# A change to a kernel

A Trainium2 kernel in raw Bass. Each change is traced through the code before it is run; then its result is given, and at the end why.

## The inputs

From the reference program:

~~~python
kernel_name = 'mk_prb_d1_jaxref_r4_5d60d1'
~~~

The reference program's inputs, by name, type and shape:

~~~text
L0_attn_x: float32 [2, 4096, 512]
L0_attn_W_to_kv: float32 [128, 512]
L0_attn_W_compress: float32 [64, 128]
L0_attn_ln_gamma: float32 [64]
L0_attn_ln_beta: float32 [64]
L0_attn_W_q_comp: float32 [64, 64]
L0_attn_W_kv_comp: float32 [128, 64]
L0_attn_W_comp2lat: float32 [128, 64]
L0_attn_W_out_res: float32 [512, 128]
L0_attn_b_out_res: float32 [512]
L0_ffn_router_w: float32 [16, 512]
L0_ffn_gate_w: float32 [16, 512, 256]
L0_ffn_up_w: float32 [16, 512, 256]
L0_ffn_down_w: float32 [16, 256, 512]
L0_ffn_shared_gate_w: float32 [512, 512]
L0_ffn_shared_up_w: float32 [512, 512]
L0_ffn_shared_down_w: float32 [512, 512]
~~~

## The kernel

This version passes the check below. Parts that the changes do not touch are left out, as marked.

~~~python
from contextlib import ExitStack
import math
import numpy as np
import concourse.bass as bass
from concourse import mybir
F32 = mybir.dt.float32
F32R = mybir.dt.float32r
BF16 = mybir.dt.bfloat16
I32 = mybir.dt.int32
ALU = mybir.AluOpType
ACT = mybir.ActivationFunctionType
AX = mybir.AxisListType
P = 128
B, T, D = 2, 4096, 512
N = B * T
E, FE, FS = 16, 256, 512
C = 64
LAT = 128
GT = 4
GROUP = GT * P
NG = N // GROUP
KD = D // P
FC = FS // P
RT = P
AHEAD = 6
NRT = 2 * N // RT + E
TILES = NRT - 1
REGION = 2 * N
LIST = E * REGION + RT
LN_EPS = 1e-5
QB = T // GROUP
BIG = 3.0e38
# ... lines 33 to 39 stand in the diff
    terms = [t for (sh, sl), (mh, ml) in pairs for t in ((sh, mh), (sh, ml), (sl, mh))]
    for i, (w, m) in enumerate(terms):
        mm = pe.matmul(dst, w, m, start=(first and i == 0), stop=(last and i == len(terms) - 1))
    return mm
def after(eng, sem, value):
    if isinstance(value, int) and value <= 0:
        return
    eng.wait_ge(sem, value)
def hold(eng, gate):
    eng.sem_inc(gate, 1)
def build(nc, x, w_kv, w_compT, gamma, beta, w_qk, w_qk_swap, w_vT, w_c2l, w_outT, b_out, routerT,
          gate_w, up_w, down_w, sh_gate, sh_up, sh_down, rope, ident_in, tri_in, route_in, upto_in, token_in, tile_p_in, fold_in, out):
    q_d = nc.dram_tensor("q_scratch", (C, N), F32, kind="Internal").ap()
    k_d = nc.dram_tensor("k_scratch", (C, N), F32, kind="Internal").ap()
    v_d = nc.dram_tensor("v_scratch", (NG, P, GT * C), F32, kind="Internal").ap()
    base_d = nc.dram_tensor("base_scratch", (N, D), F32, kind="Internal").ap()
    ew_d = nc.dram_tensor("expert_parts", (E, P, 2, 2, EH), F32, kind="Internal").ap()
    xn_d = nc.dram_tensor("xn_scratch", (N, D), F32, kind="Internal").ap()
    list_d = nc.dram_tensor("token_list", (LIST, 2), I32, kind="Internal").ap()
    max_d = nc.dram_tensor("row_maxima", (NG * GT, P), F32, kind="Internal").ap()
    parts_d = nc.dram_tensor("expert_rows", (2 * N, D), F32, kind="Internal").ap()
    with ExitStack() as ctx:
        keep = lambda name, shape, dt: ctx.enter_context(nc.sbuf_tensor(name, shape, dt))
        ident = keep("ident", [P, P], F32)
        table = keep("table", [1, 2, NRT], I32)
        upto_tiles = keep("upto_tiles", [1, E], I32)
        ids_all = keep("ids_all", [P, NRT], I32)
        rows_all = keep("rows_all", [P, NRT], I32)
        w_tiles = keep("w_tiles", [P, NRT], F32)
        floor = nc.sbuf_base
        keep("shared_space", [P, 4 * 2 * EH + AHEAD * D], F32)
        def placed(name, shape, dt, words):
            return nc.alloc_sbuf_tensor_at(name, shape, dt, offset=floor + 4 * words)
        w = placed("w", [P, 2, 2, 2, EH], F32R, 0)
        rows = placed("rows", [P, AHEAD, D], F32, 8 * EH)
        sems = lambda name, count: [ctx.enter_context(nc.semaphore(f"{name}{i}")) for i in range(count)]
        rows_in, base_in = sems("rows_in", AHEAD), sems("base_in", 4)
        w_in, st_base, stored = sems("w_in", 2), sems("st_base", 2), sems("rstored", 2)
        prepare(nc, x, w_kv, w_compT, gamma, beta, w_qk, w_qk_swap, w_vT, b_out, routerT, sh_gate, sh_up,
                sh_down, rope, ident_in, tri_in, route_in, upto_in, token_in, tile_p_in, q_d, k_d, v_d, base_d, xn_d, list_d,
                ident, table, upto_tiles, ids_all, rows_all, w_tiles, ew_d, gate_w, up_w, down_w, w, rows, rows_in, w_in, st_base, placed)
# ... lines 81 to 89 left out
        routed(nc, res, ew_d, xn_d, parts_d, ident, table, upto_tiles, ids_all, rows_all, w_tiles, q_d, k_d, v_d, max_d,
               khl, kh1, vhl, mop, queries, masks, w_kv, w_c2l, w_outT, tri_in, w_vT, gamma, beta, fold_in,
               w, rows, rows_in, w_in, stored, st_base, base_d, base, base_in)
        attend(nc, q_d, max_d, base_d, parts_d, out, ident, khl, kh1, vhl, mop, queries, masks, stored, base, base_in, placed)
def prepare(nc, x, w_kv, w_compT, gamma, beta, w_qk, w_qk_swap, w_vT, b_out, routerT, sh_gate, sh_up,
            sh_down, rope, ident_in, tri_in, route_in, upto_in, token_in, tile_p_in, q_d, k_d, v_d, base_d, xn_d, list_d,
            ident, table, upto_tiles, ids_all, rows_all, w_tiles, ew_d, gate_w, up_w, down_w, w, rows, rows_in, w_in, st_base, placed):
    ctx = ExitStack()
    with ctx:
        sb = lambda name, shape, dt=F32: ctx.enter_context(nc.sbuf_tensor(name, shape, dt))
        ps = lambda name: ctx.enter_context(nc.psum_tensor(name, [P, 512], F32))
        sem = lambda name: ctx.enter_context(nc.semaphore(name))
# ... lines 102 to 106 left out
        gam = sb("gam", [P, 1]); bet = sb("bet", [P, 1]); bias = sb("bias", [P, D])
# ... lines 108 to 121 left out
        zeros = value(xT[1][1][:, :, :]).rearrange("p k t -> p (k t)")[:, 0:2 * LIST // P // 3]
# ... lines 123 to 127 left out
        lc = sb("lc", [P, GT, C + E]); cn = sb("cn", [P, GT, 2, C]); lT = sb("lT", [C + E, GROUP])
# ... lines 129 to 137 left out
        vs = [sb(f"vs_{i}", [P, GT, C]) for i in range(2)]
# ... lines 139 to 148 left out
        setup, wc_done, wc_ev = sem("setup"), sem("wc_done"), sem("wc_ev")
# ... lines 150 to 155 left out
        qkv_done, qk_done, v_done, slot_done = sem("qkv_done"), sem("qk_done"), sem("v_done"), sem("slot_done")
# ... lines 157 to 169 left out
        loads = [(ident[:, :], ident_in), (ht[:, :], w_kv), (wcT[:, :], w_compT),
# ... lines 171 to 173 left out
                 *((gam[h:h + C, :], gamma) for h in (0, C)), *((bet[h:h + C, :], beta) for h in (0, C)),
# ... lines 175 to 205 left out
        def _(sp):
# ... lines 207 to 217 left out
            def first():
# ... lines 219 to 226 left out
                sp.wait_ge(setup, 1)
# ... lines 228 to 238 left out
            def store_ew(n, c):
# ... lines 240 to 242 left out
                for a in range(2):
                    sp.dma_start(dst[:, a, c, :], value(ewp[a][:, :])).then_inc(ew_st, 16)
# ... lines 245 to 269 left out
            def store_qkv(n, q):
                sp.wait_ge(qk_done, n + 1)
                sp.wait_ge(v_done, n + 1)
# ... lines 273 to 277 left out
                sp.dma_start(vdst, vs[q][:, :, :].rearrange("p j c -> p (j c)")).then_inc(st_qkv[q], 16)
            def first_expert():
# ... lines 280 to 285 left out
                for a in range(2):
                    for c in range(2):
                        sp.dma_start(value(w[:, 1, a, c, :]), ew_d[0][:, a, c, :]).then_inc(w_in[0], 16)
            run(sp, first, step)
        @block.tensor
        def _(pe):
# ... lines 292 to 306 left out
            def shared_down(s, j, ks=(0, FC)):
# ... lines 308 to 310 left out
                mm = parts(pe, gb[j][:, :], [([a[:, k, j * P:(j + 1) * P] for a in h], [a[:, k, :] for a in wdp])
                                             for k in range(*ks)], first=(ks[0] == 0), last=(ks[1] == FC))
                if ks[1] == FC:
                    mm.then_inc(d_done, 1)
            def turn(n, j):
# ... lines 316 to 321 left out
                for k in range(KD):
                    mm = pe.transpose(tb[1 - j % 2][:, k * P:(k + 1) * P], xn4[:, j, k * P:(k + 1) * P], ident[:, :])
# ... lines 324 to 331 left out
            def logits_back(n):
                pe.wait_ge(lT_ev, n + 1)
                after(pe, qk_done, n)
                for j in range(GT):
                    mm = pe.transpose(nb[:, j * (C + E):(j + 1) * (C + E)], lT[:, j * P:(j + 1) * P], ident[0:C + E, 0:C + E])
                mm.then_inc(lback_done, 1)
            def turn_c(n):
                pe.wait_ge(cn_done, n + 1)
                hold(pe, pe_gate)
                for j in range(GT):
                    mm = pe.transpose(nb[:, j * P:(j + 1) * P], cn[:, j, :, :].rearrange("p a c -> p (a c)"), ident[:, :])
# ... lines 343 to 360 left out
            def turn_tiles():
                pe.wait_ge(idx_done, 1)
                for c in range(2):
                    mm = pe.transpose(lb[0:1, c * HT:(c + 1) * HT], spot[0:HT, 0, c:c + 1], ident[0:HT, 0:HT])
                mm.then_inc(te_done, 1)
            def turn_numbers():
                pe.wait_ge(lf_done, 1)
                for c in range(2):
                    pe.transpose(nb[:, c * HT:(c + 1) * HT], listf[0:HT, c, :], ident[0:HT, 0:HT])
                    mm = pe.transpose(nb[:, NRT + c * HT:NRT + (c + 1) * HT], listed[0:HT, c, :, 1].bitcast(F32), ident[0:HT, 0:HT])
# ... lines 371 to 438 left out
        def _(act):
# ... lines 440 to 460 left out
            def state_high(n):
                act.wait_ge(cT_done, n + 1)
                after(act, qkv_done, n)
                act.activation(chs[:, :], nb[:, :], ACT.Identity, scale=gam[:, 0:1], bias=bet[:, 0:1]).then_inc(ch_hi, 1)
# ... lines 465 to 523 left out
        def _(dve):
# ... lines 525 to 537 left out
            def norm(n, q):
# ... lines 539 to 541 left out
                for j in range(GT):
                    i = dve.tensor_scalar(xn4[:, j, :], x4[q][:, j, :], mvx[:, j, 0:1], rsx[:, j:j + 1],
                                          ALU.subtract, ALU.mult)
# ... lines 545 to 557 left out
            def choose(n):
# ... lines 559 to 561 left out
                for c in range(2):
# ... lines 563 to 574 left out
                    if c == 0:
                        dve.scalar_tensor_tensor(out=rest[:, :, :], in0=oh[:, 0, :, :], scalar=-BIG, in1=lg,
                                                 op0=ALU.mult, op1=ALU.add).then_inc(chain, 1)
                        linked(n, 8)
            def mask_and_gap(n, q):
                after(dve, pos_done, n)
                dve.tensor_tensor(mask[:, :, :], oh[:, 0, :, :], oh[:, 1, :, :], ALU.add).then_inc(mask_done, 1)
                after(dve, w_done, n - 1)
                dve.tensor_tensor(gap[q][:, :], top[:, 1, :], top[:, 0, :], ALU.subtract).then_inc(gap_done, 1)
            def normed(n):
                dve.wait_ge(rsc_done, n + 1)
                for j in range(GT):
                    i = dve.tensor_scalar(cn[:, j, :, :], lc[:, j, 0:C].unsqueeze(1).broadcast_to([P, 2, C]),
                                          mvc[:, j, 0:1], rsc[:, j:j + 1], ALU.subtract, ALU.mult)
                i.then_inc(cn_done, 1)
            def scaled(n):
                dve.wait_ge(ch_hi, n + 1)
                dve.tensor_scalar(chf[:, :], nb[:, :], gam[:, 0:1], bet[:, 0:1], ALU.mult, ALU.add).then_inc(chain, 1)
            def state_low(n):
                linked(n, 14)
                dve.tensor_tensor(chs[C:P, :], chf[C:P, :], value(chs[C:P, :]), ALU.subtract).then_inc(ch_done, 1)
            def slots(n, q):
                dve.wait_ge(pos_done, n + 1)
                dve.tensor_tensor(pb[:, :, :], lb[:, 0:GT * E].rearrange("p (j e) -> p j e", e=E),
                                  carry[:, :].unsqueeze(1).broadcast_to([P, GT, E]), ALU.add).then_inc(chain, 1)
                linked(n, 15)
                dve.tensor_tensor(carry[:, :], lb[:, GT * E:(GT + 1) * E], carry[:, :], ALU.add).then_inc(pos_ev, 1)
                for c in range(2):
                    i = dve.tensor_tensor(pk[:, c, :, :], oh[:, c, :, :], pb[:, :, :], ALU.mult)
                i.then_inc(chain, 1)
                linked(n, 16)
                for c in range(2):
                    i = dve.tensor_reduce(slotf[:, :, c], pk[:, c, :, :], AX.X, ALU.add)
                i.then_inc(chain, 1)
                linked(n, 17)
                after(dve, scattered[q], times(n, q) * 8)
                at = slice(n * GT, (n + 1) * GT) if isinstance(n, int) else bass.ds(n * GT, GT)
                dve.tensor_copy(tok[q][:, :, :, 0], token[:, at, :])
                dve.tensor_copy(slot[q][:, :, :], slotf[:, :, :]).then_inc(slot_done, 1)
            def roped(n, q):
                dve.wait_ge(qkv_done, n + 1)
                dve.wait_ge(cs_in[q], times(n, q) + 16)
                dve.tensor_tensor(t1[:, :], nb[:, :], cs[q][:, 0, :], ALU.mult)
# ... lines 618 to 624 stand in the diff
                t = 4 * s + f
                dve.wait_ge(sg_done, t + 1)
                after(dve, h_done, t)
                dve.tensor_tensor(ht[:, :], gb[2 * (f % 2) + 1][:, :], sg[f % 2][:, :], ALU.mult).then_inc(ht_done, 1)
            def hidden_low(s, f):
                dve.wait_ge(hh_done, 4 * s + f + 1)
                dve.tensor_tensor(h[1][:, f, :], ht[:, :], value(h[0][:, f, :]), ALU.subtract).then_inc(h_done, 1)
            def turned_low(n, q, j):
                if known(n, 1) and j == 0:
                    dve.wait_ge(cleared, 48)
                dve.wait_ge(t_hi, 4 * n + j + 1)
                cols = slice(j * P, (j + 1) * P)
                dve.tensor_tensor(xT[q][1][:, :, cols], tb[1 - j % 2][:, :].rearrange("p (k t) -> p k t", k=KD),
                                  value(xT[q][0][:, :, cols]), ALU.subtract).then_inc(t_ev, 1)
            def expert_low(n, c):
                dve.wait_ge(ew_hi, 2 * n + c + 1)
                dve.tensor_tensor(ewp[1][:, :], ew[:, :], value(ewp[0][:, :]), ALU.subtract).then_inc(ew_lo, 1)
            def added(s, q, j):
                if j == 0:
                    dve.wait_ge(xb_done, s + 1)
                dve.wait_ge(d_done, 4 * s + j + 1)
                dve.tensor_tensor(xb4[q][:, j, :], gb[j][:, :], xb4[q][:, j, :], ALU.add).then_inc(d_ev, 1)
            def first():
                dve.memset(ones[:, :], 1.0)
                dve.memset(zeros, 0.0).then_inc(blank, 1)
                dve.wait_ge(blank, 1)
# ... lines 651 to 658 stand in the diff
                dve.tensor_copy(before[:, :], tri[:, 0, :])
                dve.tensor_copy(carry[:, :], rt[:, GT, :])
                dve.wait_ge(wc_done, 1)
                dve.tensor_copy(wcr[:, :, 0:C], nb[:, 0:KD * C].rearrange("p (k c) -> p k c", k=KD)).then_inc(wc_ev, 1)
                dve.wait_ge(wc_ev, 1)
                dve.tensor_copy(wcrp[0][:, :, :], wcr[:, :, :]).then_inc(wc_ev, 1)
                dve.wait_ge(wc_ev, 2)
                dve.tensor_tensor(wcrp[1][:, :, :], wcr[:, :, :], value(wcrp[0][:, :, :]), ALU.subtract).then_inc(wc_ev, 1)
                dve.wait_ge(wc_ev, 3)
                dve.tensor_copy(wqkp[0][:, :, :], wqk[:, :, :]).then_inc(wqk_ev, 1)
                dve.wait_ge(wqk_ev, 1)
                dve.tensor_tensor(wqkp[1][:, :, :], wqk[:, :, :], value(wqkp[0][:, :, :]), ALU.subtract).then_inc(wqk_ev, 1)
                for j in range(GT):
                    turned_low(0, 0, j)
            def weights_low(i):
                high, low = (wgp, wup, wdp)[i]
                dve.wait_ge(hi_done, i + 1)
                dve.tensor_tensor(low[:, :, :], staged[i], value(high[:, :, :]), ALU.subtract).then_inc(split_done, 1)
            links = [NG * LINKS]
            def link(i):
                links[0] += 1
                i.then_inc(chain, 1)
                dve.wait_ge(chain, links[0])
            def count_tiles():
                dve.wait_ge(xb_done, NG)
                dve.wait_ge(pos_ev, NG)
                link(dve.tensor_tensor(cnt[:, 0, :], carry[:, :], rt[:, GT, :], ALU.subtract))
                link(dve.tensor_scalar(cnt[:, 1, :], cnt[:, 0, :], float(RT - 1), None, ALU.add))
                link(dve.tensor_copy(cnti[:, 0, :], cnt[:, 1, :]))
                link(dve.tensor_scalar(cnti[:, 1, :], cnti[:, 0, :], RT.bit_length() - 1, None, ALU.logical_shift_right))
                link(dve.tensor_scalar(cnt[:, 2, :], cnti[:, 1, :], 1.0, None, ALU.max))
                tiles_b = lambda p, n: cnt[0:p, 2, :].unsqueeze(1).broadcast_to([p, n, E])
                tri_b = x4[1][:, :, :].rearrange("p a b -> p (a b)")[:, 0:E * E].rearrange("p (a b) -> p a b", b=E)
                link(dve.tensor_tensor(tri_b, upto[:, :, :], tiles_b(P, E), ALU.mult))
                link(dve.tensor_reduce(cnt[:, 3, :], tri_b, AX.X, ALU.add))
                link(dve.tensor_tensor(cnt[:, 4, :], cnt[:, 3, :], cnt[:, 2, :], ALU.subtract))
            def find_spots():
                wide = lambda ap: ap.unsqueeze(1).broadcast_to([P, 2, E])
                link(dve.tensor_tensor(half[:, :, :], tile_p[:, :].unsqueeze(2).broadcast_to([P, 2, E]), wide(cnt[:, 3, :]), ALU.is_ge))
                link(dve.tensor_reduce(spot[:, 0, :], half[:, :, :], AX.X, ALU.add))
                link(dve.tensor_tensor(half[:, :, :], half[:, :, :], wide(cnt[:, 2, :]), ALU.mult))
                link(dve.tensor_reduce(spot[:, 1, :], half[:, :, :], AX.X, ALU.add))
                link(dve.tensor_tensor(spot[:, 2, :], tile_p[:, :], spot[:, 1, :], ALU.subtract))
                link(dve.scalar_tensor_tensor(out=spot[:, 3, :], in0=spot[:, 0, :], scalar=float(REGION // RT),
                                              in1=spot[:, 2, :], op0=ALU.mult, op1=ALU.add))
                link(dve.tensor_scalar(spot[:, 1, :], spot[:, 3, :], float(E * REGION // RT), None, ALU.min))
                dve.tensor_copy(spoti[:, :], spot[:, 1, :]).then_inc(idx_done, 1)
            def table_of_tiles():
                dve.wait_ge(te_done, 1)
                link(dve.tensor_scalar(small[:, :], lb[0:1, 0:NRT], float(E - 1), 1.0, ALU.min, ALU.add))
                link(dve.tensor_copy(table[:, 0, :], small[:, :]))
                link(dve.tensor_scalar(table[:, 1, :], table[:, 0, :], 1, None, ALU.bitwise_and))
                link(dve.tensor_scalar(cnt[:, 4, :], cnt[:, 3, :], 1.0, None, ALU.add))
# ... lines 712 to 819 left out
        def _(pool):
            def root(n, per, mv, rs, waited, done):
                pool.wait_ge(waited, n + 1)
                hold(pool, pool_gate)
                pool.tensor_scalar(rs[:, :], mv[:, :, 1], LN_EPS, None, ALU.add).then_inc(root_chain[per], 1)
                pool.wait_ge(root_chain[per], n + 1)
                pool.tensor_tensor(rs[:, :], rs[:, :], powers[:, 0, :], ALU.pow).then_inc(done, 1)
            def biased(s, n, q):
# ... lines 828 to 834 left out
                for j in range(GT):
                    i = pool.tensor_tensor(xb4[q][:, j, :], x4[q][:, j, :], bias[:, :], ALU.add)
                i.then_inc(xb_done, 1)
            def weighted(n, q):
# ... lines 839 to 845 left out
                pool.tensor_scalar(odds[:, 1, :], odds[:, 0, :], 1.0, None, ALU.add).then_inc(odds_chain, 1)
# ... lines 847 to 850 left out
            def first():
                pool.wait_ge(setup, 1)
# ... lines 853 to 892 left out
def routed(nc, res, ew_d, xn_d, parts_d, ident, table, upto_tiles, ids_all, rows_all, w_tiles, q_d, k_d, v_d, max_d,
           khl, kh1, vhl, mop, queries, masks, w_kv, w_c2l, w_outT, tri_in, w_vT, gamma, beta, fold_in,
           w, rows, rows_in, w_in, stored, st_base, base_d, base, base_in):
    with ExitStack() as ctx:
        sb = lambda name, shape, dt=F32: ctx.enter_context(nc.sbuf_tensor(name, shape, dt))
        ps = lambda name: ctx.enter_context(nc.psum_tensor(name, [P, 512], F32))
        sem = lambda name: ctx.enter_context(nc.semaphore(name))
# ... lines 900 to 909 left out
        wc = sb("wc", [LAT, C]); wv = sb("wv3", [C, C]); gam = sb("gam3", [C, 1]); bet = sb("bet3", [C, 1])
        fold = sb("fold", [C, 2, C]); fold2 = sb("fold2", [C, P])
# ... lines 912 to 925 left out
        sum_w, fold_ev, mo_done, mo_ev, bias_ready, blank = (sem(n) for n in ("sum_w", "fold_ev", "mo_done", "mo_ev",
# ... lines 927 to 934 left out
        for n, which in ((n, which) for n in range(NG - 1, 0, -1) for which in range(3, -1, -1)):
# ... lines 936 to 947 left out
        def _(sp):
            def load(e, q, at):
# ... lines 950 to 954 left out
                for a in range(2):
                    for c in range(2):
                        sp.dma_start(value(w[:, 1 - q, a, c, :]), src[:, a, c, :]).then_inc(w_in[q], 16)
# ... lines 958 to 976 left out
        def _(pe):
# ... lines 978 to 988 left out
            def turn(t):
                for k in range(KD):
                    mm = pe.transpose(tb[t % 2][:, k * P:(k + 1) * P], rows[:, t % AHEAD, k * P:(k + 1) * P], ident[:, :])
# ... lines 992 to 1005 left out
            def turn_hidden(t):
                pe.wait_ge(h_done, t + 1)
                after(pe, hT_lo, t)
                for k in range(FK):
                    mm = pe.transpose(hb[:, k * P:(k + 1) * P], h[t % 2][:, k * P:(k + 1) * P], ident[:, :])
# ... lines 1011 to 1029 left out
            def turn_lowest():
                pe.wait_ge(low_done, NG)
                pe.wait_ge(m_red, FIRST_MAX[NG])
                pe.transpose(mb[0][0:NG * GT, 0:P], lowest[:, :], ident[:, :]).then_inc(lowt_done, 1)
            def fold_weights(step):
# ... lines 1035 to 1037 left out
                elif step == 1:
                    pe.wait_ge(fold_ev, 3)
                    pe.wait_ge(mo_ev, 1)
                    mm = pe.matmul(mb[1][0:C, 0:P], wv[:, :], fold[:, :, :].rearrange("c a m -> c (a m)"), start=True, stop=True)
# ... lines 1042 to 1080 left out
        def _(act):
# ... lines 1082 to 1115 left out
            def load_folds():
                act.wait_ge(highs, 4 * NG)
                act.wait_ge(k_low, NG)
                for dst, src in ((wz, w_kv), (wo, w_outT), (wc[:, :], w_c2l), (wv[:, :], w_vT), (gam[:, :], gamma),
                                 (bet[:, :], beta), (fold[:, 0, :], fold_in)):
# ... lines 1121 to 1130 left out
            def load_queries(k):
# ... lines 1132 to 1134 left out
                act.dma_start(value(qlm[k][C:C + 1, :]), max_d.rearrange("(g j) p -> g (j p)", j=GT)[ORDER[k]:ORDER[k] + 1, :]
# ... lines 1136 to 1139 left out
            for t in range(TILES):
# ... lines 1141 to 1165 left out
                if t == LAST_SLOT + 2:
# ... lines 1167 to 1169 left out
                    act.dma_start(max_d[:, :], value(turned_max[:, :])).then_inc(max_st, 16)
            act.wait_ge(q_in, 96)
            act.wait_ge(m_done, FIRST_MAX[NG])
            for k in range(2):
                act.copy(qh[k][:, :], qa[k][:, :]).then_inc(q_split, 1)
            downed(TILES - 1)
        @block.vector
        def _(dve):
            def turned(t):
                dve.wait_ge(t_hi, t + 1)
                dve.tensor_tensor(rT[t % 2][1][:, :, :], tb[t % 2][:, :].rearrange("p (k t) -> p k t", k=KD),
                                  value(rT[t % 2][0][:, :, :]), ALU.subtract).then_inc(t_lo, 1)
            def hidden(t):
                dve.wait_ge(sg_done, t + 1)
                after(dve, hb_done, t - 1)
                dve.tensor_tensor(h[t % 2][:, :], gu[t % 2][:, FE:2 * FE], sg[t % 2][:, :], ALU.mult).then_inc(h_done, 1)
            def hidden_turned(t):
                dve.wait_ge(hT_hi, t + 1)
                dve.tensor_tensor(hT[t % 2][1][:, :, :], hb[:, 0:FE].rearrange("p (k t) -> p k t", k=FK),
                                  value(hT[t % 2][0][:, :, :]), ALU.subtract).then_inc(hT_lo, 1)
            def split_low(n, which):
                q, at = n % 2, slice(n * GROUP, (n + 1) * GROUP)
                if which == 0:
                    dve.wait_ge(highs, 4 * n + 1)
                    dve.tensor_tensor(khl[C:P, at], ka[q][C:P, :], value(khl[C:P, at]), ALU.subtract).then_inc(k_low, 1)
                if which == 3:
                    dve.wait_ge(highs, 4 * n + 4)
                    dve.tensor_tensor(vhl[:, n, :, C:2 * C], va[q][:, :, :], value(vhl[:, n, :, 0:C]),
                                      ALU.subtract).then_inc(v_low, 1)
            def reduce_max(g):
                n, j, c, width = unit(g)
                dve.wait_ge(m_done, g + 1)
                if g == FIRST_MAX[n]:
                    after(dve, low_done, n - 1)
                dve.tensor_reduce(mx[n % 2][:, j, c:c + 1], mb[g % 2][:, 0:width], AX.X, ALU.max).then_inc(m_red, 1)
                if g + 1 == FIRST_MAX[n + 1]:
                    dve.wait_ge(m_red, g + 1)
                    dve.tensor_reduce(lowest[:, GT * n:GT * n + GT], mx[n % 2][:, :, 0:KEY_GROUPS[n]], AX.X, ALU.max,
                                      negate=True).then_inc(low_done, 1)
            def fold_inputs():
                dve.wait_ge(const_in, CONSTS)
# ... lines 1211 to 1219 stand in the diff
            for q in range(2):
                i = dve.memset(value(qlm[q][C:P, :]), 0.0)
            i.then_inc(q_blank, 1)
            turned(0)
            turned(1)
            for t in range(TILES):
                hidden(t)
                if t == 1:
                    dve.tensor_copy(identb[:, :], ident[:, :])
                    dve.wait_ge(tri_done, 16)
                    dve.tensor_copy(future[:, :], tri[:, :]).then_inc(bias_ready, 1)
                if t == 3:
                    split_low(0, 0)
                    split_low(0, 3)
                for g in maxima(t)[:2]:
                    reduce_max(g)
                if t + 2 < TILES:
                    turned(t + 2)
                for g in maxima(t)[2:]:
                    reduce_max(g)
                for n, which in splits[t]:
                    split_low(n, which)
                hidden_turned(t)
                if t == FOLD_LOAD + 2:
                    fold_inputs()
                if t == FOLD + 3:
                    folded_low()
            for k in range(2):
                dve.wait_ge(q_split, k + 1)
                dve.tensor_tensor(qlm[k][0:C, :], qa[k][0:C, :], value(qh[k][0:C, :]), ALU.subtract)
        @block.gpsimd
        def _(pool):
            def gather(t):
                after(pool, t_done, t - AHEAD + 1)
                pool.indirect_dma_start(rows[:, t % AHEAD, :], None, xn_d[:, :],
                                        bass.IndirectOffsetOnAxis(ap=rows_all[:, t:t + 1], axis=0)).then_inc(rows_in[t % AHEAD], 16)
            def scatter(t):
                pool.wait_ge(d_ev, t + 2)
                pool.indirect_dma_start(parts_d[:, :], bass.IndirectOffsetOnAxis(ap=ids_all[:, t:t + 1], axis=0),
                                        res[t % 2][:, :], None, bounds_check=2 * N - 1, oob_is_err=False
                                        ).then_inc(stored[t % 2], 16)
            for t in range(TILES):
                if t > 0:
                    scatter(t - 1)
                if t + AHEAD < TILES:
                    gather(t + AHEAD)
                n, part = divmod(t, 8)
                at = slice(n * GROUP, (n + 1) * GROUP)
                if n < NG and part == 0:
                    pool.memset(value(kh1[C:P, at]), 0.0).then_inc(blank, 1)
                if n < NG and part == 4:
                    pool.wait_ge(blank, 2 * n + 1)
                    pool.memset(value(kh1[C:C + 1, at]), 1.0).then_inc(blank, 1)
            scatter(TILES - 1)
            pool.wait_ge(blank, 2 * NG)
def attend(nc, q_d, max_d, base_d, parts_d, out, ident, khl, kh1, vhl, mop, queries, masks, stored, base, base_in, placed):
    with ExitStack() as ctx:
        sb = lambda name, shape, dt=F32: ctx.enter_context(nc.sbuf_tensor(name, shape, dt))
        ps = lambda name, banks=1: ctx.enter_context(nc.psum_tensor(name, [P, 512 * banks], F32))
        sem = lambda name: ctx.enter_context(nc.semaphore(name))
        NE, NP, NQ, NB = 2, 4, 3, 4
        LAG = 3
        SCALE = C ** -0.5
        qa, qh, qlm = [*queries[0], placed("qa_2", [P, GROUP], F32, 8 * EH + 4 * GROUP)], queries[1], [
            *queries[2], placed("qlm_2", [P, GROUP], F32R, 8 * EH + 5 * GROUP)]
        identb, future = masks
        last = sb("last", [P, 2], F32R)
        ex = [sb(f"ex_{i}", [P, 2 * GROUP]) for i in range(NE)]
        prp = [[placed(f"pr_{i}{c}", [P, 2 * GROUP], F32R, 4 * EH - (4 - 2 * i - a) * 2 * GROUP) for a, c in enumerate("hl")]
               for i in range(2)]
        prp += [[sb(f"pr_{i}{c}", [P, 2 * GROUP], F32R) for c in "hl"] for i in range(2, NP)]
        oT = [[placed(f"oT_{i}{c}", [P, GROUP], F32R, 8 * EH + (2 * i + a) * GROUP) for a, c in enumerate("hl")] for i in range(2)]
        lr = [sb(f"lr_{i}", [P, 2 * GT]) for i in range(2)]
        sc = [ps(f"sc{i}", 2) for i in range(2)]
        ob = [ps("ob0"), ps("ob1")]
        pj = [ps("pj0"), ps("pj1")]
        q_in, one_in, two_in, out_st = [[sem(f"{name}{i}") for i in range(count)] for name, count in
# ... lines 1297 to 1303 stand in the diff
        out_g = out.rearrange("b t d -> (b t) d").rearrange("(g j p) d -> g p j d", j=GT, p=P)
        rows_of_max = max_d.rearrange("(g j) p -> g (j p)", j=GT)
        def spread(n, lo, hi):
            own = GT * (n % QB)
            wide = [(n, kb, 2) for kb in range(0, own, 2)]
            narrow = [(n, own + d, 1) for d in range(GT)]
            at = lambda rows, late: [(lo + (hi - lo) * (i + late) / len(rows), row) for i, row in enumerate(rows)]
            return at(wide, 0.0) + at(narrow, 0.5) if wide else at(narrow, 0.5)
        steps = []
        for k in range(NG):
            steps += [row for _, row in sorted(spread(ORDER[k], 0.0, 1.0), key=lambda item: item[0])]
        rank = {n: k for k, n in enumerate(ORDER)}
        group_steps = [[i for i, row in enumerate(steps) if row[0] == n] for n in ORDER]
        first, final = [rows[0] for rows in group_steps], [rows[-1] for rows in group_steps]
        finish = {final[k] + LAG: k for k in range(NG)}
        project_at, free = {}, 0
        for k in range(NG):
            for j in range(GT):
                free = max(free, final[k] + LAG + 2)
                project_at[free] = (k, j)
                free += 2 if free < len(steps) else 1
        TAIL = max(project_at) + 1
        split_at = {first[k] - 6: k for k in range(2, NG)}
        def span(i):
            n, kb, count = steps[i]
            off = max(0, kb - GT * (n % QB)) * P
            return slice(off, GROUP * count)
        block = ctx.enter_context(nc.Block())
        @block.sync
        def _(sp):
            def load_queries(k):
                q, at = k % NQ, slice(ORDER[k] * GROUP, (ORDER[k] + 1) * GROUP)
                if k < NQ:
                    sp.wait_ge(blank, 1)
                else:
                    sp.wait_ge(s_done, final[k - NQ] + 1)
                for half in (slice(0, C), slice(C, P)):
                    sp.dma_start(qa[q][half, :], q_d[:, at]).then_inc(q_in[q], 16)
                sp.dma_start(value(qlm[q][C:C + 1, :]), rows_of_max[ORDER[k]:ORDER[k] + 1, :]).then_inc(q_in[q], 16)
            def load_base(k):
# ... lines 1344 to 1355 left out
                if k:
                    store_out(k - 1)
            for j in range(GT):
                sp.wait_ge(p_ev, GT * (NG - 1) + j + 1)
                sp.dma_start(out_g[ORDER[NG - 1]][:, j, :], base[(NG - 1) % NB][:, j, :]).then_inc(out_st[(NG - 1) % NB], 16)
            for b in range(NB):
                sp.wait_ge(out_st[b], 16 * NG // NB + (16 * (GT - 1) if b == (NG - 1) % NB else 0))
        @block.tensor
        def _(pe):
            def scores(i):
                n, kb, count = steps[i]
                k = rank[n]
                if i == first[k] and k >= 2:
                    pe.wait_ge(q_low, k - 1)
                after(pe, e_done, i - 1)
                at, to, own = n // QB * T + kb * P, span(i).start, kb - GT * (n % QB)
                for c in range(count):
                    dst, key = sc[i % 2][:, c * GROUP + to:(c + 1) * GROUP], slice(at + c * P, at + (c + 1) * P)
                    pe.matmul(dst, khl[:, key], qh[k % NQ][:, to:GROUP], start=True, stop=False)
                    mm = pe.matmul(dst, kh1[:, key], qlm[k % NQ][:, to:GROUP], start=False, stop=own < 0)
                if own >= 0:
                    mm = pe.matmul(sc[i % 2][:, to:to + P], future[:, :], identb[:, :], start=False, stop=True)
                mm.then_inc(s_done, 1)
            def outputs(i):
                n, kb, count = steps[i]
                k = rank[n]
                pe.wait_ge(low_done, i + 1)
                if i == first[k]:
                    after(pe, o_ev, k - 1)
                    after(pe, l_ev, k - 1)
                to = span(i).start
                for c in range(count):
                    b, at = n // QB * QB + (kb + c) // GT, slice(c * GROUP + to, (c + 1) * GROUP)
                    for a in range(2):
                        mm = pe.matmul(ob[k % 2][:, to:GROUP], vhl[:, b, (kb + c) % GT, :], prp[i % NP][a][:, at],
                                       start=(i == first[k] and c == 0 and a == 0),
                                       stop=(i == final[k] and c == count - 1 and a == 1))
                mm.then_inc(pv_done, 1)
            def project(k, j):
# ... lines 1395 to 1403 stand in the diff
            pe.wait_ge(ready, 1)
            for i in range(TAIL):
                if i < len(steps):
                    scores(i)
                if LAG <= i < len(steps) + LAG:
                    outputs(i - LAG)
                if i in project_at:
                    project(*project_at[i])
        @block.scalar
        def _(act):
            def queries_high(k):
                q = k % NQ
                act.wait_ge(q_in[q], 48 * ((k - 2) // NQ if q == 2 else (k - NQ) // NQ) + 48)
                if k >= NQ:
                    act.wait_ge(s_done, final[k - NQ] + 1)
                act.copy(qh[q][:, :], qa[q][:, :]).then_inc(q_high, 1)
            def exps(i):
                act.wait_ge(s_done, i + 1)
                after(act, low_done, i - NE + 1)
                after(act, pv_done, i - NP + 1)
                for dst in (ex[i % NE], prp[i % NP][0]):
                    e = act.activation(dst[:, span(i)], sc[i % 2][:, span(i)], ACT.Exp, scale=SCALE)
                e.then_inc(e_done, 1)
            def output_high(k):
                act.wait_ge(pv_done, final[k] + 1)
                after(act, p_done, GT * (k - 1))
                act.copy(oT[k % 2][0][:, :], ob[k % 2][:, :]).then_inc(o_hi, 1)
            for i in range(TAIL):
                if i < len(steps):
                    exps(i)
                if i in split_at:
                    queries_high(split_at[i])
                if i in finish:
                    output_high(finish[i])
        @block.vector
        def _(dve):
            def queries_low(k):
                q = k % NQ
                dve.wait_ge(q_high, k - 1)
                dve.tensor_tensor(qlm[q][0:C, :], qa[q][0:C, :], value(qh[q][0:C, :]), ALU.subtract).then_inc(q_low, 1)
            def make_low(i):
                dve.wait_ge(e_done, i + 1)
                after(dve, pv_done, i - NP + 1)
                dve.tensor_tensor(prp[i % NP][1][:, span(i)], ex[i % NE][:, span(i)], value(prp[i % NP][0][:, span(i)]),
# ... lines 1448 to 1454 stand in the diff
                    dve.reciprocal(lr[k % 2][:, :], ob[k % 2][:, 0:2 * GT]).then_inc(l_ev, 1)
                    dve.wait_ge(l_ev, k + 1)
                    dve.wait_ge(two_in[k % NB], 16 * (k // NB + 1))
                row = base[k % NB][:, j, :]
# ... lines 1459 to 1465 stand in the diff
                    make_low(i)
                if i in split_at:
                    queries_low(split_at[i])
                if i in finish:
                    output_low(finish[i])
                if i in project_at:
                    combine(*project_at[i])
        @block.gpsimd
        def _(pool):
            def add_rows(k, c):
                if c == 0:
                    pool.wait_ge(base_in[k % NB], 16 * (k // NB) + 16)
                else:
                    pool.wait_ge(one_in[k % NB], 16 * (k // NB + 1))
                pool.dma_start(base[k % NB][:, :, :], parts_g[c * NG + ORDER[k]], accum_op=ALU.add
                               ).then_inc((one_in, two_in)[c][k % NB], 16)
            pool.wait_ge(stored[0], 16 * (TILES - TILES // 2))
            pool.wait_ge(stored[1], 16 * (TILES // 2))
            add_rows(0, 0)
            for k in range(NG):
                if k + 1 < NG:
                    add_rows(k + 1, 0)
                add_rows(k, 1)
def rope_tables():
    f = np.float32
    inv = f(1.0) / np.power(f(10000.0), np.arange(0, C, 2, dtype=f) / f(C)).astype(f)
    angle = np.arange(T, dtype=f)[:, None] * inv[None, :]
    cos, sin = np.cos(angle).astype(f), np.sin(angle).astype(f)
    cos = np.concatenate([cos, cos], axis=1).T
    sin = np.concatenate([-sin, sin], axis=1).T
    one = np.stack([np.concatenate([cos, cos]), np.concatenate([sin, sin])], axis=1)
    seq = one.reshape(2 * C, 2, QB, GROUP).transpose(2, 0, 1, 3)
    return np.ascontiguousarray(np.concatenate([seq] * B))
def shape_tables():
    f = np.float32
    i = np.arange(P)
    tri = np.stack([(i[:, None] < i[None, :]).astype(f), np.where(i[None, :] > i[:, None], f(NEG), f(0)).astype(f)])
    rev = np.tile((E - np.arange(E)).astype(f), (P, GT, 1))
    start = np.tile((np.arange(E) * REGION).astype(f), (P, 1, 1))
    upto = (np.arange(E)[None, :] <= np.arange(E)[:, None]).astype(f)
    upto = np.tile(upto, (P, 1, 1))
# ... lines 1507 to 1514 stand in the diff
    from concourse.bass_utils import run_bass_kernel_spmd
    a = {name: np.asarray(v) for name, v in inputs.items()}
    wq, wkv = a["L0_attn_W_q_comp"], a["L0_attn_W_kv_comp"]
    wqT, wkT, wvT = wq.T, wkv[:C].T, wkv[C:].T
    swap = lambda w: np.concatenate([w[:, C // 2:], w[:, :C // 2]], axis=1)
    ident, tri, route, upto, token, tile_p, fold = shape_tables()
    arrays = {
        "x": a["L0_attn_x"].reshape(N, D), "w_kv": a["L0_attn_W_to_kv"], "w_compT": a["L0_attn_W_compress"].T,
        "gamma": a["L0_attn_ln_gamma"][:, None], "beta": a["L0_attn_ln_beta"][:, None],
        "w_qk": np.concatenate([wqT, wkT], axis=1), "w_qk_swap": np.concatenate([swap(wqT), swap(wkT)], axis=1),
        "w_vT": wvT, "w_c2l": a["L0_attn_W_comp2lat"], "w_outT": a["L0_attn_W_out_res"].T, "b_out": a["L0_attn_b_out_res"],
        "routerT": a["L0_ffn_router_w"].T, "gate_w": a["L0_ffn_gate_w"], "up_w": a["L0_ffn_up_w"],
        "down_w": a["L0_ffn_down_w"], "sh_gate": a["L0_ffn_shared_gate_w"], "sh_up": a["L0_ffn_shared_up_w"],
        "sh_down": a["L0_ffn_shared_down_w"], "rope": rope_tables(), "ident_in": ident, "tri_in": tri,
        "route_in": route, "upto_in": upto, "token_in": token, "tile_p_in": tile_p,
        "fold_in": fold,
    }
    arrays = {name: np.ascontiguousarray(v) for name, v in arrays.items()}
    nc = bacc.Bacc("TRN2", target_bir_lowering=False, num_devices=1)
    args = {name: nc.dram_tensor(name, v.shape, mybir.dt.from_np(v.dtype), kind="ExternalInput").ap()
            for name, v in arrays.items()}
    out = nc.dram_tensor("out", (B, T, D), F32, kind="ExternalOutput").ap()
    build(nc, **args, out=out)
    r = run_bass_kernel_spmd(nc, [arrays], core_ids=[0])
    return r.results[0]["out"]
~~~

## The check

Each version is built for the chip and then run in the instruction-level simulator with its race detector on. The run must end, and the outputs must be finite and agree with the reference within bounds. A version can fail by a data race, a semaphore race, a deadlock, NaN or inf, wrong values, a read of memory that it has not written, or a refusal by the build. The simulator fills memory that was never written with NaN and refuses most reads of bytes that still belong to an earlier tile.

## Change 1, to the kernel above

~~~diff
--- before.py
+++ after.py
@@ -33,7 +33,7 @@
 NEG = -1.0e30
 EW = KD * 2 * FE + FE // P * D
 EH = EW // 2
-CA = C + 1
+ONE = C // 2
 def value(ap):
     return ap.bitcast(F32)
 def parts(pe, dst, pairs, first=True, last=True):
@@ -618,7 +618,8 @@
                 dve.tensor_tensor(t2[:, :], tb[0][:, :], cs[q][:, 1, :], ALU.mult).then_inc(rope_done, 1)
                 after(dve, st_qkv[q], times(n, q) * 3)
                 dve.wait_ge(cn_done, n + 1)
-                dve.tensor_copy(vs[q][:, :, 0:C - 1], cn[:, :, 0, 0:C - 1]).then_inc(v_done, 1)
+                dve.tensor_copy(vs[q][:, :, 0:ONE], cn[:, :, 0, 0:ONE])
+                dve.tensor_copy(vs[q][:, :, ONE + 1:C], cn[:, :, 0, ONE + 1:C]).then_inc(v_done, 1)
                 dve.wait_ge(rope_done, n + 1)
                 dve.tensor_tensor(qks[q][:, :], t1[:, :], t2[:, :], ALU.add).then_inc(qk_done, 1)
             def hidden(s, f):
@@ -651,8 +652,8 @@
                 dve.memset(zeros.bitcast(I32).rearrange("p (c o) -> p c o", o=2)[:, :, 0], 2 * N)
                 for i, number in enumerate((-0.5, -1.0, math.e)):
                     dve.memset(powers[:, i, :], number)
-                dve.memset(vs[0][:, :, C - 1:C], 1.0)
-                dve.memset(vs[1][:, :, C - 1:C], 1.0).then_inc(setup, 1)
+                dve.memset(vs[0][:, :, ONE:ONE + 1], 1.0)
+                dve.memset(vs[1][:, :, ONE:ONE + 1], 1.0).then_inc(setup, 1)
                 norm_sums(0, 0)
                 norm(0, 0)
                 dve.wait_ge(consts, CONSTS)
@@ -1211,9 +1212,9 @@
                 dve.tensor_tensor(wz, wz, wo, ALU.add).then_inc(sum_w, 1)
                 dve.tensor_scalar(fold[:, 0, :], fold[:, 0, :], gam[:, 0:1], None, ALU.mult).then_inc(fold_ev, 1)
                 dve.wait_ge(fold_ev, 1)
-                dve.tensor_copy(fold[:, 0, C - 1:C], bet[:, :]).then_inc(fold_ev, 1)
+                dve.tensor_copy(fold[:, 1, :], fold[:, 0, :]).then_inc(fold_ev, 1)
                 dve.wait_ge(fold_ev, 2)
-                dve.tensor_copy(fold[:, 1, :], fold[:, 0, :]).then_inc(fold_ev, 1)
+                dve.tensor_copy(fold[:, 0, ONE:ONE + 1], bet[:, :]).then_inc(fold_ev, 1)
             def folded_low():
                 dve.wait_ge(mo_ev, 3)
                 dve.tensor_tensor(mop[1][:, :], mo2, value(mop[0][:, :]), ALU.subtract).then_inc(mo_ev, 1)
@@ -1297,7 +1298,7 @@
                                                  (("q_in", NQ), ("one_in", NB), ("two_in", NB), ("out_st", NB))]
         blank, ready, q_high, q_low = sem("a_blank"), sem("a_ready"), sem("q_high"), sem("q_low")
         s_done, e_done, pv_done, low_done = sem("s_done"), sem("e_done"), sem("pv_done"), sem("low_done")
-        o_hi, o_ev = sem("o_hi"), sem("o_ev")
+        o_hi, o_low, o_ev = sem("o_hi"), sem("o_low"), sem("o_ev")
         l_done, l_ev, p_done, p_ev = sem("al_done"), sem("l_ev"), sem("p_done"), sem("p_ev")
         base_g = base_d.rearrange("(g j p) d -> g p j d", j=GT, p=P)
         parts_g = parts_d.rearrange("(g j p) d -> g p j d", j=GT, p=P)
@@ -1395,9 +1396,7 @@
                 if j == 0:
                     pe.wait_ge(o_ev, k + 1)
                     for i in range(GT):
-                        for c in range(2):
-                            mm = pe.matmul(ob[k % 2][:, 2 * i:2 * i + 2], oT[k % 2][c][:, i * P:(i + 1) * P], last[:, :],
-                                           start=(c == 0), stop=(c == 1))
+                        mm = pe.matmul(ob[k % 2][:, 2 * i:2 * i + 2], oT[k % 2][0][:, i * P:(i + 1) * P], last[:, :], start=True, stop=True)
                     mm.then_inc(l_done, 1)
                 after(pe, p_ev, GT * k + j - 1)
                 parts(pe, pj[j % 2][:, :], [([a[:, j * P:(j + 1) * P] for a in oT[k % 2]], [a[:, :] for a in mop])]).then_inc(p_done, 1)
@@ -1448,7 +1447,10 @@
                                   ALU.subtract).then_inc(low_done, 1)
             def output_low(k):
                 dve.wait_ge(o_hi, k + 1)
-                dve.tensor_tensor(oT[k % 2][1][:, :], ob[k % 2][:, :], value(oT[k % 2][0][:, :]), ALU.subtract).then_inc(o_ev, 1)
+                dve.tensor_tensor(oT[k % 2][1][:, :], ob[k % 2][:, :], value(oT[k % 2][0][:, :]), ALU.subtract).then_inc(o_low, 1)
+                dve.wait_ge(o_low, k + 1)
+                dve.tensor_tensor(oT[k % 2][0][C + ONE:C + ONE + 1, :], ob[k % 2][ONE:ONE + 1, :], value(oT[k % 2][0][ONE:ONE + 1, :]),
+                                  ALU.subtract).then_inc(o_ev, 1)
             def combine(k, j):
                 if j == 0:
                     dve.wait_ge(l_done, k + 1)
@@ -1459,7 +1461,9 @@
                 dve.wait_ge(p_done, GT * k + j + 1)
                 dve.scalar_tensor_tensor(out=row, in0=pj[j % 2][:, :], scalar=lr[k % 2][:, 2 * j:2 * j + 1], in1=row,
                                          op0=ALU.mult, op1=ALU.add).then_inc(p_ev, 1)
-            dve.tensor_copy(last[:, :], ident[:, C - 1:C + 1]).then_inc(ready, 1)
+            for i in range(2):
+                one = dve.tensor_tensor(last[:, i:i + 1], ident[:, ONE:ONE + 1], ident[:, C + ONE:C + ONE + 1], ALU.add)
+            one.then_inc(ready, 1)
             dve.memset(value(qlm[2][C:P, :]), 0.0).then_inc(blank, 1)
             for i in range(TAIL):
                 if i < len(steps):
@@ -1507,8 +1511,8 @@
     token = np.arange(2 * N, dtype=np.int32).reshape(2, NG * GT, P).transpose(2, 1, 0)
     tile_p = (np.arange(P)[:, None] + np.array([0, NRT // 2])[None, :]).astype(f)
     fold = np.eye(C, dtype=f)
-    fold[C - 1, :] = -1
-    fold[:, C - 1] = 0
+    fold[ONE, :] = -1
+    fold[:, ONE] = 0
     return np.eye(P, dtype=f), tri, np.concatenate([rev, start], axis=1), upto, token, tile_p, fold
 def kernel(**inputs):
     import concourse.bacc as bacc
~~~

### Trace

1. The hunks in order:
 - `CA` goes and `ONE = C // 2` = 32 arrives.
 - `roped`: the copy into `vs[q]` splits into columns 0..31 and 33..63, with `v_done` on the second.
 - `first`: the ones column of `vs[0]` and `vs[1]` moves from 63 to 32, with `setup` on the last memset.
 - `fold_inputs`: the copy of half 0 to half 1 now precedes the `bet` insert, at column 32. `fold_ev` is still used.
 - `attend`: a new semaphore `o_low`.
 - `project`: one matmul per `i` against `oT[..][0]`, in bank `ob[k % 2]`.
 - `output_low`: the low subtract increments `o_low`, and a second subtract writes row 96 of `oT[k % 2][0]` and increments `o_ev`.
 - `last`: two tensor_tensor columns, each ident column 32 plus column 96.
 - Host `fold`: row and column 32 instead of 63.

2. Names. `CA` has no use in the printed lines; the left-out ones are not judged. `ONE` is defined at module level, before every use. `o_low` is a fresh semaphore in `attend`, beside `low_done`, and clashes with nothing printed there. It adds one semaphore. The full count cannot be formed from the print.

3. `vs`. Columns 0..31 and 33..63 are written per group, and column 32 once by memset. Together that is 32 + 31 + 1 = 64, so every column is written. Can the store run before the first copy lands? `store_qkv` waits `v_done >= n + 1`, which is raised by the second copy. The Vector queue is strict FIFO per the Trainium skill's PSUM page, and the two copies touch disjoint columns. The skill also describes a drain after each Vector operation, so the earlier copy ends before the later one signals. WAR against the old store: `after(dve, st_qkv[q], times(n, q) * 3)` stands ahead of both copies. The memset of column 32 precedes every store by `sp.wait_ge(setup, 1)`. `v_done` still rises once per group, so its count stays n + 1.

4. `fold_inputs`. The scale writes `fold[:, 0, :]` and brings `fold_ev` to 1. After the wait on 1, the copy reads half 0, writes half 1, and brings it to 2. After the wait on 2, `bet` goes into half 0, column 32, giving 3. The overwrite is thus ordered behind the copy's read. PE waits `fold_ev` 3 before the matmul that reads both halves. Half 1, column 32 is the host's zero times gamma, which is 0; half 0, column 32 holds beta.

5. Host values. With `fold[32, :] = -1` and `fold[:, 32] = 0`, the missing channel is rebuilt as minus the sum of the other 63, which holds because `cn` is mean-subtracted over C. Entry [32, 32] becomes 0, leaving that column free for beta. The old scheme did the same at 63. The scale by `gam[:, 0:1]` is per channel row, so row 32 gets its own gamma. The identity survives the move.

6. What `ob` holds. `vhl` carries the high half of v in columns 0..63 and the low in 64..127. Column 32 is exactly 1 and its low is 1 - 1 = 0. So row 32 of `ob[k % 2]` is the softmax sum l, and row 96 is 0. ACT copies all of it to `oT[..][0]` as F32R; the first DVE subtract makes `oT[..][1]`, with row 32 = l - high(l) and row 96 = 0.

7. The second subtract. It reads `ob[k % 2][32:33, :]` in PSUM and `oT[..][0]` row 32 in SBUF, and writes row 96 of `oT[..][0]`. Operands: one PSUM input and one SBUF input, so the one-PSUM-input limit holds; starts 32, 32 and 96 lie on quadrant boundaries. Input and output start in different quadrants. The Trainium skill's hang rule concerns two SBUF tensor inputs in different quadrants, and here there is only one. Its held rule merely delays an instruction. The output is F32R, like the tile's other writer.

8. Does row 96 corrupt the projection? `project` multiplies all 128 rows of both `oT` halves by `mop`. Row 96 of `mop` derives from `fold[:, 1, 32]` = 0 (step 4) through `wv` and the following product, so it is 0, high and low. The low of l times 0 adds nothing. Had the old copy order stayed, beta would have been counted again there; the reorder closes that. Row 32 gives high(l) * beta from `oT[..][0]` and low(l) * beta from `oT[..][1]`, as before. The intermediate `fold2` and `mop` lines are partly omitted, but the shapes [C, 2, C] to [C, P] agree with this reading.

9. The sum matmul. `last` columns are e32 + e96, so output columns 2i and 2i+1 both equal high(l) + low(l). The old form summed the same two numbers over two matmuls. Moving width 2, output [128, 2] and K = 128 are unchanged. Each matmul has start=True. Four of them in one bank each clear the bits, but none accumulates, so nothing is lost. `reciprocal` reads `ob[:, 0:8]`, all eight columns written and positive.

10. Ordering of `oT`.
 - k = 0: ACT raises `o_hi` to 1; DVE subtract 1 raises `o_low` to 1; DVE waits 1; subtract 2 raises `o_ev` to 1; PE waits `o_ev` 1. Subtract 1 reads row 96 of `oT[0][0]` before subtract 2 overwrites it, closed by the `o_low` wait.
 - k = 2: ACT waits `p_done` 4, meaning project(0) is complete, and PE had waited `o_ev` 1 there. So ACT's overwrite of `oT[0][0]`, row 96 included, follows DVE's write transitively.
 - k = 15: `o_low` 16, `o_ev` 16, one of each per k, so exact counts match.

11. PSUM. Can PE or ACT touch `ob[k % 2]` during subtract 2? PE's sum matmuls wait `o_ev` k+1. `outputs` for k+2 waits `o_ev` and `l_ev` at k+1. ACT's copy ended before `o_hi`. PE works on the other `ob` bank meanwhile. No overlap remains.

12. `last`. Both inputs are `ident` from partition 0, written long before. `ready` is on the second column's write, and PE waits it before its loop; FIFO completion covers the first. The next Vector operation, the `qlm[2]` memset, touches other bytes.

13. Deadlock. The `o_low` wait is met by the instruction just ahead on the same engine, so no new cycle forms.

14. Weighing. No fault was found on the printed lines. The riskiest new access is the write to row 96 of `oT[k % 2][0]`, closed in order by `dve.wait_ge(o_low, k + 1)` and in value by the copy of `fold` before `bet` enters. Residual risk lies in the partition move 32 to 96 and in omitted uses of `CA` or column 63. A pass is expected.

Verdict before the run: it passes the check (chance of passing: 88 in 100).

### Result

The version passed the check.

## Why change 1 passed

A near version failed with a data race:

~~~text
RaceCondition: Single-core race (core 0)
WRITE(oT_0h_28578) without proper synchronization with prior op READ(oT_0h_28578) which is DVE instruction #1981, but this WRITE is only synchronized with DVE instructions through #1978.
Prior Instruction I-31683 : DVE TensorTensor wait:S[o_hi]>=1 out=[dt.float32r@oT_0l_28579_set:[[512, 128], [1, 512]]] in=[dt.float32@ob0_set:[[512, 128], [1, 512]], dt.float32@oT_0h_28578_set:[[512, 128], [1, 512]]] op=AluOpType.subtract 
[cut]
~~~

From that version to this one:

~~~diff
--- before.py
+++ after.py
@@ -1299,5 +1299,5 @@
         blank, ready, q_high, q_low = sem("a_blank"), sem("a_ready"), sem("q_high"), sem("q_low")
         s_done, e_done, pv_done, low_done = sem("s_done"), sem("e_done"), sem("pv_done"), sem("low_done")
-        o_hi, o_ev = sem("o_hi"), sem("o_ev")
+        o_hi, o_low, o_ev = sem("o_hi"), sem("o_low"), sem("o_ev")
         l_done, l_ev, p_done, p_ev = sem("al_done"), sem("l_ev"), sem("p_done"), sem("p_ev")
         base_g = base_d.rearrange("(g j p) d -> g p j d", j=GT, p=P)
@@ -1448,5 +1448,6 @@
             def output_low(k):
                 dve.wait_ge(o_hi, k + 1)
-                dve.tensor_tensor(oT[k % 2][1][:, :], ob[k % 2][:, :], value(oT[k % 2][0][:, :]), ALU.subtract)
+                dve.tensor_tensor(oT[k % 2][1][:, :], ob[k % 2][:, :], value(oT[k % 2][0][:, :]), ALU.subtract).then_inc(o_low, 1)
+                dve.wait_ge(o_low, k + 1)
                 dve.tensor_tensor(oT[k % 2][0][C + ONE:C + ONE + 1, :], ob[k % 2][ONE:ONE + 1, :], value(oT[k % 2][0][ONE:ONE + 1, :]),
                                   ALU.subtract).then_inc(o_ev, 1)
~~~

The riskiest spot is row 96 of `oT[k % 2][0]`. The first subtract in `output_low` reads all 128 rows of that tile. The second overwrites row `C + ONE` = 96 with the low part of l. That is a write after read between two Vector instructions.

The line that keeps it right is `dve.wait_ge(o_low, k + 1)`, met by the increment on the first subtract. The near version had neither. Its message names the `oT_0h` read by DVE instruction #1981, the subtract with output `oT_0l`. The later write was synchronized only through #1978. The writer's own line is cut; it is likely the row 96 subtract, since only that pair differs. The deciding rule comes from the message: the checker does not count queue order as ordering such a pair.

By the skill's model of held Vector instructions, the second subtract's SBUF input starts in quadrant 1 after one in quadrant 0. It would therefore start only once the first had finished. The near version might be safe on a chip for that reason; not run.

The values hold too. `fold[:, 1, :]` is copied before `bet` enters, so row 96 carries no second beta into the projection. `last` adds rows 32 and 96, replacing the dropped matmul on `oT[..][1]`.

The trace in hindsight. The forecast was right. Step 10 decided it: it found that the first subtract reads row 96 before the second overwrites it, and closed this with the `o_low` wait, exactly the line missing from the near version. Its counts recompute: `p_done` 4 at k = 2, and 16 for `o_low` and `o_ev` after k = 15.

Step 8 rested on left-out lines for `fold2` and `mop`, and step 2 on unseen uses of `CA`. The pass settles both within the simulator, along with the move from partition 32 to 96. Step 3's inference from the drain is not established for the chip: the skill says a drain is not a data-visibility fence.

To carry over. When a change adds an in-place overwrite of part of a tile that the preceding instruction on the same Vector queue reads, check for a semaphore increment on that reader and a wait before the overwrite. Queue order alone did not satisfy this checker.
